# A change to a kernel

A Trainium2 kernel in raw Bass for eight cores. Each change is traced through the code before it is run; then its result is given, and at the end why.

## The inputs

The reference program's inputs, by name, type and shape, before any split over the cores:

~~~text
x: float32 [64, 64, 256]
ctx_2048: float32 [64, 64, 256]
L0_xattn_ln_w: float32 [256]
L0_xattn_ln_b: float32 [256]
L0_xattn_wq: float32 [2048, 256]
L0_xattn_wq_scale: float32 []
L0_xattn_q_in_scale: float32 [256]
L0_xattn_wqx: float32 [2048, 256]
L0_xattn_wqx_scale: float32 []
L0_xattn_qx_in_scale: float32 [256]
L0_xattn_wk: float32 [1024, 256]
L0_xattn_wk_scale: float32 []
L0_xattn_k_in_scale: float32 [256]
L0_xattn_wv: float32 [1024, 256]
L0_xattn_wv_scale: float32 []
L0_xattn_v_in_scale: float32 [256]
L0_xattn_w_kv_x: float32 [2048, 256]
L0_xattn_qln_w: float32 [128]
L0_xattn_qln_b: float32 [128]
L0_xattn_kln_w: float32 [128]
L0_xattn_kln_b: float32 [128]
L0_xattn_qxln_w: float32 [128]
L0_xattn_qxln_b: float32 [128]
L0_xattn_kxln_w: float32 [128]
L0_xattn_kxln_b: float32 [128]
L0_xattn_wproj: float32 [256, 4096]
L0_xattn_proj_w_scale: float32 []
L0_xattn_proj_in_scale: float32 []
L0_xattn_proj_smooth: float32 [4096]
L0_ffn_gate_w: float32 [8, 256]
L0_ffn_w1: float32 [8, 256, 176]
L0_ffn_w3: float32 [8, 256, 176]
L0_ffn_w2: float32 [8, 176, 256]
L0_ffn_sw1: float32 [256, 352]
L0_ffn_sw3: float32 [256, 352]
L0_ffn_sw2: float32 [352, 256]
~~~

## The kernel

This version passes the check below. Parts that the changes do not touch are left out, as marked.

~~~python
from contextlib import ExitStack
import concourse.bass as bass
from concourse import mybir
F32 = mybir.dt.float32
F16 = mybir.dt.float16
BF16 = mybir.dt.bfloat16
U16 = mybir.dt.uint16
ALU = mybir.AluOpType
ACT = mybir.ActivationFunctionType
AX = mybir.AxisListType
P = 128
H = 256
KC = H // P
NH, G = 16, 8
E, I, SI = 8, 176, 352
# ... lines 16 to 19 left out
BLK = 512
# ... lines 21 to 50 left out
def bass_xattn_moe(nc, x, cond, w_blocks, kv_blocks, proj_blocks, w1T, w3T, w2, gateT, vecs, out):
    es = ExitStack()
    with es:
        def sb(name, shape, dt=F32):
            return es.enter_context(nc.sbuf_tensor(name, shape, dt))
        def sem(name):
            return es.enter_context(nc.semaphore(name))
# ... lines 58 to 89 left out
        zln = sb("zln", [P, H])
        zT = sb("zT", [P, KC, P])
        condT = sb("condT", [P, KC, P])
        xs = sb("xs", [P, 4, KC, P], BF16)
        xm = sb("xm", [P, 4, KC, P], BF16)
        xq = sb("xq", [P, 4, KC, P], BF16)
        xp = sb("xp", [P, 4, 2, KC, P], F16)
        raw = sb("raw", [P, 2, 12, P])
        stats = sb("stats", [P, 2, 12, 6])
        st_a = sb("st_a", [P, 12])
        st_b = sb("st_b", [P, 12])
        minus_mean = sb("minus_mean", [P, 2, 12])
        shift = sb("shift", [P, 2, 12])
        rstd = sb("rstd", [P, 2, 12])
        qkT = sb("qkT", [P, 12, P])
        vals = sb("vals", [P, 4, BLK])
        smax = sb("smax", [P, 8])
        shifted = sb("shifted", [P, 8, 64])
        ex = sb("ex", [P, 8, 64])
# ... lines 109 to 115 stand in the diff
        x1 = sb("x1", [P, H])
        x1keep = sb("x1keep", [P, H])
        f_stat = sb("f_stat", [P, 6])
        f_mv = sb("f_mv", [P, 2])
        f_r = sb("f_r", [P, 1])
        xn = sb("xn", [P, H])
        xnT = sb("xnT", [P, 2, KC, P])
        g_col = sb("g_col", [P, 8])
        g_sh = sb("g_sh", [P, E])
        g_ex = sb("g_ex", [P, E])
        g_sc = sb("g_sc", [P, E])
        g_gt = sb("g_gt", [P, E, E])
        g_eq = sb("g_eq", [P, E, E])
        g_rank = sb("g_rank", [P, E])
        g_sel = sb("g_sel", [P, E])
        comb = sb("comb", [P, E])
        rest = sb("rest", [P, E])
        comb3 = sb("comb3", [P, 4, 32], BF16)
        combT = sb("combT", [P, P], BF16)
        combs = sb("combs", [P, 2 * NU, P])
        th = sb("th", [P, DEPTH, 2, P])
# ... lines 137 to 143 stand in the diff
        s_wkv = [sem(f"wkv_in{i}") for i in range(4)]
        s_wp = [sem(f"wproj_in{j}") for j in range(4)]
        s_up = sem("wup_in")
        in_abs_ready, abs_turned, peak_spread = sem("in_abs_ready"), sem("abs_turned"), sem("peak_spread")
        const_step = sem("const_step")
        tab_step = sem("tab_step")
        pad_zeroed = sem("pad_zeroed")
        apart = sem("apart")
        x_in, c_in, r_in, out_sent = sem("x_in"), sem("cond_in"), sem("res_in"), sem("out_sent")
        z_transposed, c_transposed = sem("z_transposed"), sem("cond_transposed")
        proj_done, qk_transposed, scores_done = sem("proj_done"), sem("qk_transposed"), sem("scores_done")
        p_transposed, pv_done, o_done = sem("p_transposed"), sem("pv_done"), sem("o_done")
        xn_transposed, gate_done, comb_transposed = sem("xn_transposed"), sem("gate_done"), sem("comb_transposed")
        spread_done, up_done, down_done = sem("spread_done"), sem("up_done"), sem("down_done")
        zT_ready, condT_ready, raw_ready, v_ready = sem("zT_ready"), sem("condT_ready"), sem("raw_ready"), sem("v_ready")
        qkT_ready, exp_done, pT_ready, cat_scaled = sem("qkT_ready"), sem("exp_done"), sem("pT_ready"), sem("cat_scaled")
        xnT_ready, gexp_done, combT_ready = sem("xnT_ready"), sem("gate_exp_done"), sem("combT_ready")
        combs_ready, tanh_done = sem("combs_ready"), sem("tanh_done")
        first_in = sem("first_in")
        ln1_step, xqkv_step, xx_step = sem("ln1_step"), sem("xqkv_step"), sem("xx_step")
# ... lines 164 to 169 left out
        def by(per, t, k):
            return max(0, min(per * t + k, per * TILES))
        def has(t, j=0):
            return 0 <= 4 * t + j < QUADS
        def ffn(t):
            return 0 <= t < TILES
        def in_drain(f):
            return f >= TILES - 2
        def last_tile(f):
            return f == TILES - 1
        def ups(f, j, place):
            if not ffn(f):
                return ()
            return (UP_AT_LAST if last_tile(f) else UP_AT_DRAIN if in_drain(f) else UP_AT).get((j, place), ())
        def gates(f, j, place):
            if not ffn(f):
                return ()
            return (GATE_AT_LAST if last_tile(f) else GATE_AT_DRAIN if in_drain(f) else UP_AT).get((j, place), ())
        def tanhs(f, j, place):
            if not ffn(f):
                return ()
            return (TANH_AT_LAST if last_tile(f) else TANH_AT_DRAIN if in_drain(f) else UP_AT).get((j, place), ())
        def earlier(u):
            return u + DEPTH * ((NU - 1 - u) // DEPTH)
        def downs(f, j, place):
# ... lines 195 to 202 stand in the diff
            banks = (V_BANK, P_BANK[1], P_BANK[0], H_BANK) if last_tile(f) else (H_BANK, *P_BANK) if in_drain(f) else (H_BANK,)
            return bank[banks[u % len(banks)]]
        def run(eng, step):
            for j in (0, 1, 2, 3):
                step(-1, j)
            for t in range(TILES + 2):
                for j in range(4):
                    step(t, j)
        def spread_to(f, q, a, b):
            where = (T_BANK[0], S_BANK, T_BANK[1], T_BANK[0]) if last_tile(f) else (T_BANK[0], Y_BANK, T_BANK[0], T_BANK[0])
            return bank[where[q]][:, P * a:P * b]
        block = es.enter_context(nc.Block())
        @block.sync
        def _(sp):
            sp.dma_start(xin[:, :], x[0:P, :]).then_inc(x_in, 16)
            sp.dma_start(vec[:, :], vecs).then_inc(s_vec, 16)
            def load_kv(h):
                for v in range(2):
                    sp.dma_start(w_kv[:, h, v, :, :], kv_blocks[2 * h + v, :, :].rearrange("p (c n) -> p c n", c=KC))\
# ... lines 222 to 260 left out
        def _(pool):
            done = [0]
            def made(instruction):
                instruction.then_inc(const_step, 1)
                done[0] += 1
                pool.wait_ge(const_step, done[0])
# ... lines 267 to 272 left out
            made(pool.memset(minus_half[:, :], -0.5))
            load_attn(0, 0)
            load_attn(0, 1)
            def identity(m):
                made(pool.memset(m[:, :], 0.0))
                made(pool.affine_select(out=m[:, :], in_=m[:, :], compare_op=ALU.not_equal, fill=1.0, base=0,
                                        pattern=[[-1, P]], channel_multiplier=1))
            identity(ident)
            def expert_band(q):
                rows = expert_rows[32 * q:32 * q + 32, :]
                made(pool.affine_select(out=rows, in_=rows, compare_op=ALU.is_ge, fill=0.0, base=0,
                                        pattern=[[1, 2 * NU * P]], channel_multiplier=-I))
                made(pool.affine_select(out=rows, in_=rows, compare_op=ALU.is_ge, fill=0.0, base=I - 1,
                                        pattern=[[-1, 2 * NU * P]], channel_multiplier=I))
            def setup_later(t, j):
                if (t, j) == (-1, 0):
                    made(pool.memset(eps_head[:, :, :], P * EPS))
                    load_attn(0, 2)
                    load_attn(0, 3)
                if (t, j) == (-1, 1):
                    for blk in range(4):
                        load_attn(1, blk)
                if (t, j) == (-1, 2):
                    load_attn(2, 1)
                    load_attn(2, 2)
# ... lines 298 to 305 stand in the diff
                if (t, j) == (0, 2):
                    load_proj(2)
                    load_proj(3)
                if (t, j) == (0, 3):
                    made(pool.memset(expert_rows[:, :], 1.0))
                    expert_band(0)
                if (t, j) == (1, 0):
                    pool.wait_ge(ln1_pow, by(2, t + 1, 2))
                    identity(ident16)
                    expert_band(1)
                if (t, j) == (1, 1):
                    pool.wait_ge(p_ready, by(4, t, j))
                    expert_band(2)
                if (t, j) == (1, 2):
                    made(pool.memset(tri[:, :, :], 1.0))
                    pool.wait_ge(p_ready, by(4, t, j))
                    made(pool.affine_select(out=tri[:, :, :], in_=tri[:, :, :], compare_op=ALU.is_ge, fill=0.0, base=-1,
                                            pattern=[[1, E], [-1, E]], channel_multiplier=0))
                    made(pool.memset(comb3[:, :, :], 0.0))
                    made(pool.memset(comb3[:, 0, E:NE], 0.5))
# ... lines 326 to 329 left out
            def step(t, j):
# ... lines 331 to 347 left out
                if has(t, j):
# ... lines 349 to 351 left out
                    t2, j2 = back(t, j, 2)
                    pool.wait_ge(xhat_ready, by(4, t2, j2 + 1))
                    pool.wait_ge(xhat_act, by(4, t2, j2 + 1))
# ... lines 355 to 379 left out
                t1, j1 = back(t, j, 1)
                if has(t1, j1):
                    pool.wait_ge(exp_done, by(4, t1, j1 + 1))
                    pool.wait_ge(soft_step, by(16, t1, 4 * j1 + 4))
                    t2, j2 = back(t, j, 2)
                    pool.wait_ge(p_transposed, by(4, t2, j2 + 1))
# ... lines 386 to 403 left out
        def _(act):
            act.wait_ge(const_step, 1)
            act.activation(g_ex[:, :], minus_half[:, 0:E], ACT.Exp)
            act.wait_ge(tab_step, 1)
            def step(t, j):
                b = j % 2
                t1, j1 = back(t, j, 1)
                t2, j2 = back(t, j, 2)
                cross1 = j1 >= 2
                def evac_T(blk):
                    ln = (V_KXLN if cross1 else V_KLN) if blk == 0 else (V_QXLN if cross1 else V_QLN)
                    act.wait_ge(qk_transposed, by(12, t1, 3 * j1 + blk + 1))
                    if blk == 0:
                        act.wait_ge(scores_done, by(4, t2, j2 + 1))
                    tb = T_BANK[blk % 2]
                    act.activation(qkT[:, 4 * blk:4 * blk + 4, :].rearrange("p a b -> p (a b)"), bank[tb][:, :],
                                   ACT.Identity, scale=ln_scale[:, (ln - V_QLN) // 2:(ln - V_QLN) // 2 + 1],
                                   bias=vec[:, ln + 1:ln + 2]).then_inc(qkT_ready, 1)
                def evac_raw(blk):
                    act.wait_ge(proj_done, by(16, t, 4 * j + blk + 1))
                    act.wait_ge(qk_transposed, by(12, t2, 3 * j2 + blk + 1))
                    act.activation(raw[:, b, 4 * blk:4 * blk + 4, :].rearrange("p a b -> p (a b)"),
                                   bank[P_BANK[blk % 2]][:, :], ACT.Copy).then_inc(raw_ready, 1)
                def evac_values():
# ... lines 428 to 434 stand in the diff
                    if q == 0:
                        act.wait_ge(act_ready, by(NU, t - 3, NU))
                    n = min(4, 2 * NU - 4 * q)
                    act.wait_ge(spread_done, by(NB, t - 2, q + 1))
                    act.activation(combs[:, 4 * q:4 * q + n, :].rearrange("p c n -> p (c n)"),
                                   spread_to(t - 2, q, 0, n), ACT.Copy).then_inc(combs_ready, 1)
# ... lines 441 to 452 stand in the diff
                    f = t - 2
                    for u in tanhs(f, j, place):
                        act.wait_ge(up_done, by(NU, f, u + 1))
                        if u >= DEPTH:
                            act.wait_ge(gated, by(14, f, 2 * (u - DEPTH) + 1))
                        else:
                            act.wait_ge(gated, by(14, f - 1, 2 * earlier(u) + 1))
                        act.activation(th[:, u % DEPTH, :, :].rearrange("p c n -> p (c n)"), up_bank(f, u)[:, 0:256], ACT.Tanh,
                                       scale=0.5).then_inc(tanh_done, 1)
                if has(t, j):
                    evac_raw(0)
                if has(t1, j1):
                    evac_T(0)
                if has(t, j):
                    evac_raw(1)
                if has(t1, j1):
                    evac_T(1)
                if has(t, j):
                    evac_raw(2)
                if has(t1, j1):
                    evac_T(2)
                if ffn(t - 2) and not last_tile(t - 2) and j == 1:
                    spread_out(1)
                tanh("early")
                if ffn(t - 1) and j == 3:
                    act.wait_ge(xn_transposed, by(1, t - 1, 1))
                    act.wait_ge(up_done, by(NU, t - 3, NU))
                    act.activation(xnT[:, (t - 1) % 2, :, :].rearrange("p c n -> p (c n)"), bank[T_BANK[0]][:, 0:H],
                                   ACT.Copy).then_inc(xnT_ready, 1)
# ... lines 482 to 491 stand in the diff
                    act.wait_ge(xqkv_step, by(8, t, 1))
                    for c in range(KC):
                        last = act.activation(zT[:, c, :], bank[T_BANK[0]][:, c * P:c * P + P], ACT.Identity,
                                              scale=vec[:, V_LNW + c:V_LNW + c + 1], bias=vec[:, V_LNB + c:V_LNB + c + 1])
                    last.then_inc(zT_ready, 1)
                if has(t) and j == 0:
                    act.wait_ge(c_transposed, by(1, t, 1))
                    act.wait_ge(proj_done, by(16, t - 1, 16))
                    act.activation(condT[:, :, :].rearrange("p c n -> p (c n)"), bank[T_BANK[0]][:, 0:H],
                                   ACT.Copy).then_inc(condT_ready, 1)
                if j == 0:
                    scale_cat(0)
# ... lines 504 to 510 stand in the diff
                    act.activation(ex[:, :, :], shifted[:, :, :], ACT.Exp, scale=SCALE).then_inc(exp_done, 1)
                if j > 0:
                    evac_values()
                if j > 0:
                    scale_cat(0)
                if last_tile(t - 2) and j == 0:
                    spread_out(0)
                    spread_out(1)
                    spread_out(2)
                tanh("mid")
                if ffn(t - 2) and not last_tile(t - 2) and j == 0:
                    spread_out(0)
                if j == 0:
                    evac_values()
                if ffn(t - 1) and j == 3:
                    act.wait_ge(gate_step, by(17, t - 1, 2))
                    act.activation(g_ex[:, :], g_sh[:, :], ACT.Exp).then_inc(gexp_done, 1)
                if ffn(t - 2) and not last_tile(t - 2) and j == 1:
# ... lines 529 to 541 stand in the diff
        def _(dve):
            dve.memset(w_up[:, :, :, FI:256 * NU], 0.0).then_inc(pad_zeroed, 1)
            dve.memset(w_down[96:128, 2 * NU - 1, :], 0.0).then_inc(pad_zeroed, 1)
            in_scales = vec[:, V_IN:V_IN + 8].rearrange("p (a c) -> p a c", c=KC)
            def peaks():
                dve.wait_ge(s_vec, 16)
                dve.tensor_reduce(in_abs[:, :], in_scales, AX.X, ALU.max, apply_absolute_value=True).then_inc(in_abs_ready, 1)
                dve.reciprocal(inv_in[:, :], vec[:, V_IN:V_IN + 8])
                dve.reciprocal(inv_smooth[:, :], vec[:, V_SMOOTH:V_SMOOTH + 32])
                dve.tensor_scalar(ln_scale[:, :], vec[:, V_QLN:V_QLN + 8:2], float(P) ** 0.5, None, ALU.mult)
                dve.tensor_tensor(out_scale[:, :], vec[:, V_PW:V_PW + 1], vec[:, V_PI:V_PI + 1], ALU.mult).then_inc(tab_step, 1)
                dve.wait_ge(abs_turned, 1)
                dve.tensor_reduce(peak_row[:, :], bank[S_BANK][0:4, 0:P], AX.X, ALU.max).then_inc(tab_step, 1)
                dve.wait_ge(tab_step, 2)
                dve.tensor_copy(peak_rows[:, :], peak_row[:, :].broadcast_to([4, P])).then_inc(tab_step, 1)
            def tables():
                dve.wait_ge(peak_spread, 1)
                dve.tensor_scalar(in_peak[:, :], bank[S_BANK][:, P:P + 4], 1e-30, None, ALU.max).then_inc(tab_step, 1)
                dve.wait_ge(tab_step, 4)
# ... lines 561 to 569 left out
                dve.wait_ge(const_step, 4)
# ... lines 571 to 616 left out
            def step(t, j):
                b = j % 2
                t1, j1 = back(t, j, 1)
                t2, j2 = back(t, j, 2)
                t3, j3 = back(t, j, 3)
# ... lines 622 to 625 left out
                if has(t3, j3):
                    t4, j4 = back(t, j, 4)
                    clip, binade, magic, push, pull = quantise(
                        quant_step, t3, cat[:, :, :].rearrange(flat), catm[:, :, :].rearrange(flat),
                        catq[:, :, :].rearrange(flat), 20, 5 * j3,
                        lambda: dve.wait_ge(o_done, by(4, t4, j4 + 1)))
                def head_stats(blk):
# ... lines 633 to 635 left out
                    if blk == 0:
                        dve.wait_ge(rstd_step, by(44, t2, 11 * j2 + 11))
# ... lines 638 to 649 left out
                def finish(f):
# ... lines 651 to 654 left out
                    dve.tensor_tensor(yout[:, :], bank[Y_BANK][:, 0:H], (x1 if last_tile(f) else x1keep)[:, :], ALU.add)\
# ... lines 656 to 661 left out
                sc = bank[S_BANK][:, :].rearrange("p (g t) -> p g t", t=64)
# ... lines 663 to 692 left out
                    whole = "p a b c -> p (a b c)"
                    xclip, xbinade, xmagic, xpush, xpull = quantise(
                        xqkv_step, t + 1, xs[:, 0:3].rearrange(whole), xm[:, 0:3].rearrange(whole),
                        xq[:, 0:3].rearrange(whole), 8, 1, nothing)
                if has(t) and j == 0:
                    xclip, xbinade, xmagic, xpush, xpull = quantise(
                        xx_step, t, xs[:, 3].rearrange(flat), xm[:, 3].rearrange(flat),
                        xq[:, 3].rearrange(flat), 8, 1, nothing)
                    xhi, xlo = split_input(xx_step, t, (TX,))
                yhi = ylo = nothing
                if has(t) and has(t + 1) and j == 3:
                    yhi, ylo = split_input(xqkv_step, t + 1, (TQ, TK, TV))
                due = ffn(t - 2) and j == 0
                def rank_greater():
                    if due:
                        dve.wait_ge(gate_step, by(17, t - 2, 5))
                        dve.tensor_tensor(g_gt[:, :, :], sc_f, sc_e, ALU.is_gt).then_inc(gate_step, 1)
                def rank_equal():
                    if due:
# ... lines 712 to 718 stand in the diff
                    if due:
                        dve.wait_ge(gate_step, by(17, t - 2, 8))
                        dve.tensor_tensor(g_gt[:, :, :], g_gt[:, :, :], g_eq[:, :, :], ALU.add).then_inc(gate_step, 1)
                def rank_sum():
                    if due:
                        dve.wait_ge(gate_step, by(17, t - 2, 9))
                        dve.tensor_reduce(g_rank[:, :], g_gt[:, :, :], AX.X, ALU.add).then_inc(gate_step, 1)
                def select():
                    if due:
                        dve.wait_ge(gate_step, by(17, t - 2, 10))
                        dve.scalar_tensor_tensor(g_sel[:, :], g_rank[:, :], 1.5, g_sc[:, :], ALU.is_lt,
                                                 ALU.mult).then_inc(gate_step, 1)
                def select_sum():
                    if due:
                        dve.wait_ge(gate_step, by(17, t - 2, 11))
                        dve.tensor_reduce(g_col[:, 3:4], g_sel[:, :], AX.X, ALU.add).then_inc(gate_step, 1)
                def select_inverse():
                    if due:
                        dve.wait_ge(gate_step, by(17, t - 2, 12))
# ... lines 738 to 742 left out
                def weights_high():
                    if due:
                        dve.wait_ge(gate_step, by(17, t - 2, 14))
                        dve.wait_ge(comb_transposed, by(1, t - 3, 1))
                        dve.tensor_copy(comb3[:, 0, 0:E], comb[:, :]).then_inc(gate_step, 1)
                def weights_rest():
                    if due:
                        dve.wait_ge(gate_step, by(17, t - 2, 15))
                        dve.tensor_tensor(rest[:, :], comb[:, :], comb3[:, 0, 0:E], ALU.subtract).then_inc(gate_step, 1)
                def weights_middle():
                    if due:
                        dve.wait_ge(gate_step, by(17, t - 2, 16))
                        dve.tensor_copy(comb3[:, 1, 0:E], rest[:, :]).then_inc(gate_step, 1)
                def weights_low():
                    if due:
                        dve.wait_ge(gate_step, by(17, t - 2, 17))
                        dve.tensor_tensor(comb3[:, 2, 0:E], rest[:, :], comb3[:, 1, 0:E], ALU.subtract).then_inc(comb3_ready, 1)
                rank_greater()
                rank_equal()
                if has(t3, j3):
                    dve.wait_ge(cat_scaled, by(8, t3, 2 * j3 + 2))
# ... lines 764 to 796 left out
                if has(t1, j1):
                    dve.wait_ge(scores_done, by(4, t1, j1 + 1))
                    dve.tensor_reduce(smax[:, :], sc, AX.X, ALU.max).then_inc(soft_step, 1)
                weights_middle()
                if has(t1, j1):
                    dve.wait_ge(soft_step, by(16, t1, 4 * j1 + 1))
                    dve.wait_ge(exp_done, by(4, t2, j2 + 1))
# ... lines 804 to 830 left out
                if has(t1, j1):
                    dve.wait_ge(exp_done, by(4, t1, j1 + 1))
                    dve.wait_ge(p_ready, by(4, t2, j2 + 1))
# ... lines 834 to 842 left out
                if has(t1, j1):
                    dve.wait_ge(soft_step, by(16, t1, 4 * j1 + 3))
# ... lines 845 to 867 left out
                if has(t3, j3):
                    dve.wait_ge(o_done, by(4, t3, j3 + 1))
                    if j3 == 0:
                        dve.wait_ge(r_in, by(16, t3, 16))
                    else:
                        dve.wait_ge(o_added, by(4, t3, j3))
                    if j3 == 3:
                        dve.wait_ge(x1_kept, by(1, t3 - 1, 1))
                    dst = x1 if j3 == 3 else xres
                    dve.scalar_tensor_tensor(dst[:, :], bank[S_BANK][:, 0:H], out_scale[:, :], xres[:, :],
# ... lines 878 to 887 left out
        def _(pe):
            pe.wait_ge(const_step, 3)
            def transposes(dst, src, n):
                for i in range(n):
                    last = nc.tensor.transpose(bank[dst][:, i * P:i * P + P], src(i), ident[:, :])
                return last
            pe.wait_ge(in_abs_ready, 1)
            nc.tensor.transpose(bank[S_BANK][0:4, 0:P], in_abs[:, :], ident[:, :]).then_inc(abs_turned, 1)
            pe.wait_ge(tab_step, 3)
            nc.tensor.matmul(bank[S_BANK][:, P:P + 4], peak_rows[:, :], ident[0:4, 0:4], start=True, stop=True)\
              .then_inc(peak_spread, 1)
            def step(t, j):
                b = j % 2
                t1, j1 = back(t, j, 1)
                t2, j2 = back(t, j, 2)
                t3, j3 = back(t, j, 3)
                cross = j >= 2
                def transpose_qk(blk):
                    pe.wait_ge((xhat_ready, xhat_act, xhat_pool)[blk], by(4, t1, j1 + 1))
                    if blk == 0:
                        pe.wait_ge(qkT_ready, by(12, t2, 3 * j2 + 3))
                        if has(t + 1) and j == 3:
                            pe.wait_ge(zT_ready, by(1, t + 1, 1))
                        if ffn(t - 2) and j == 0:
                            pe.wait_ge(xnT_ready, by(1, t - 2, 1))
                        if ffn(t - 2) and j == 1:
                            pe.wait_ge(combs_ready, by(NB, t - 2, 1))
                        if ffn(t - 2) and j == 2:
                            pe.wait_ge(combs_ready, by(NB, t - 2, 3))
                        if ffn(t - 2) and j == 3:
                            pe.wait_ge(combs_ready, by(NB, t - 2, 4))
# ... lines 919 to 925 stand in the diff
                    by_head = tb[:, :].rearrange("p (g b h s) -> p g h b s", g=2, b=2, h=2)
                    for i in range(4):
                        dst = tb[:, i * P:i * P + P] if blk == 0 else by_head[:, i // 2, i % 2]
                        last = nc.tensor.transpose(dst, raw[:, 1 - b, 4 * blk + i, :], ident[:, :])
                    last.then_inc(qk_transposed, 1)
                def project(blk):
                    if blk == 0:
                        pe.wait_ge(raw_ready, by(12, t1, 3 * j1 + 3))
                        if j == 0 and t == 0:
                            pe.wait_ge(first_in, 8)
                        elif j == 0:
                            pe.wait_ge(xqkv_step, by(8, t, 8))
                        if j == 2:
                            pe.wait_ge(condT_ready, by(1, t, 1))
                    elif blk == 1:
                        if (t, j) == (0, 0):
                            pe.wait_ge(first_in, 16)
                        if j == 2:
                            pe.wait_ge(xx_step, by(8, t, 8))
                        pe.wait_ge(v_ready, by(4, t1, j1 + 1))
                    else:
                        pe.wait_ge(raw_ready, by(12, t, 3 * j + blk - 1))
                    if (t, j, blk) == (0, 0, 3):
                        pe.wait_ge(first_in, 24)
                    dst = bank[P_BANK[blk % 2]][:, :]
                    if cross and blk in (0, 3):
                        if t == 0:
                            pe.wait_ge(s_wkv[2 * (j - 2) + blk // 3], 16)
                        for c in range(KC):
                            last = nc.tensor.matmul(dst, condT[:, c, :], w_kv[:, j - 2, blk // 3, c, :],
                                                    start=(c == 0), stop=(c == KC - 1))
                    else:
                        ty = {0: TK, 3: TV}.get(blk, TX if cross else TQ)
                        i = attn_block(j, blk)
                        if t == 0:
                            pe.wait_ge(s_attn[i], 16)
                        for c in range(KC):
                            for part in range(2):
# ... lines 964 to 981 stand in the diff
                    if last_tile(fu):
                        pe.wait_ge(xnT_ready, by(1, fu, 1))
                        if u in (1, 2, 3):
                            pe.wait_ge(gated, by(14, fu - 1, (12, 10, 14)[u - 1]))
                        elif u > 3:
                            pe.wait_ge(gated, by(14, fu, 2 * (u - 3)))
                    elif u == 0:
                        pe.wait_ge(gate_step, by(17, fu, 2))
                    elif in_drain(fu) and u == 1:
                        pe.wait_ge(raw_ready, by(12, TILES - 1, 12))
                    elif in_drain(fu) and u == 2:
                        pe.wait_ge(v_ready, by(4, TILES - 1, 4))
                    else:
                        pe.wait_ge(gated, by(14, fu, 2 * (u - 2 if in_drain(fu) else u)))
                    for w in range(2):
                        for ch in range(2):
                            dst = up_bank(fu, u)[:, 256 * w + P * ch:256 * w + P * ch + P]
                            at = 256 * u + P * ch
                            for c in range(KC):
                                last = nc.tensor.matmul(dst, w_up[:, w, c, at:at + P], xnT[:, fu % 2, c, :],
                                                        start=(c == 0), stop=(c == KC - 1))
                    last.then_inc(up_done, 1)
                def down(fu, u):
                    pe.wait_ge(act_ready, by(NU, fu, u + 1))
                    if u == 0 and last_tile(fu):
                        pe.wait_ge(out_ready, by(1, fu - 1, 1))
                    elif u == 0:
                        pe.wait_ge(combs_ready, by(NB, fu, 2))
                    for ch in range(2):
                        last = nc.tensor.matmul(bank[Y_BANK][:, 0:H], act_ff[:, u % DEPTH, ch, :], w_down[:, 2 * u + ch, :],
                                                start=(u == 0 and ch == 0), stop=(u == NU - 1 and ch == 1))
                    last.then_inc(down_done, 1)
# ... lines 1014 to 1025 stand in the diff
                        pe.wait_ge(combs_ready, by(NB, t - 2, 1))
                        pe.wait_ge(qkT_ready, by(12, t1, 3 * j1 + 3))
                    elif q == 3:
                        pe.wait_ge(combs_ready, by(NB, t - 2, 1 if last_tile(t - 2) else 3))
                        pe.wait_ge(qkT_ready, by(12, t1, 3 * j1 + 3))
                        if has(t + 1):
                            pe.wait_ge(zT_ready, by(1, t + 1, 1))
                    for i in range(4 * q, min(4 * q + 4, 2 * NU)):
                        last = nc.tensor.matmul(spread_to(t - 2, q, i % 4, i % 4 + 1),
                                                expert_rows[:, P * i:P * i + P], combT[:, :], start=True, stop=True)
                    last.then_inc(spread_done, 1)
                def feed(place):
                    for u in ups(t - 2, j, place):
                        up(u)
                    for u in downs(t - 2, j, place):
                        down(t - 2, u)
                if (t, j) == (2, 1):
                    pe.wait_ge(s_wd, 32)
                if (t, j) == (1, 3):
# ... lines 1045 to 1051 stand in the diff
                if has(t1, j1):
                    transpose_qk(0)
                if has(t, j):
                    project(1)
                if has(t1, j1):
                    transpose_qk(1)
                if has(t, j):
                    project(2)
                if has(t1, j1):
                    transpose_qk(2)
                feed("early")
                if ffn(t - 1) and j == 3:
                    pe.wait_ge(ln2_step, by(3, t - 1, 3))
                    pe.wait_ge(combs_ready, by(NB, t - 2, NB))
                    pe.wait_ge(qkT_ready, by(12, t1, 3 * j1 + 3))
                    transposes(T_BANK[0], lambda i: xn[:, i * P:i * P + P], 2).then_inc(xn_transposed, 1)
                if has(t2, j2):
                    pe.wait_ge(p_ready, by(4, t2, j2 + 1))
                    pe.wait_ge(qkT_ready, by(12, t1, 3 * j1 + 2))
                    transposes(T_BANK[1], lambda i: probs[:, i, :], 4).then_inc(p_transposed, 1)
                if has(t1, j1):
                    pe.wait_ge(qkT_ready, by(12, t1, 3 * j1 + 3))
                    t4, j4 = back(t, j, 4)
# ... lines 1075 to 1083 stand in the diff
                    pe.wait_ge(qkT_ready, by(12, t1, 3 * j1 + 3))
                    transposes(T_BANK[0], lambda i: zln[:, i * P:i * P + P], 2).then_inc(z_transposed, 1)
                if has(t, j):
                    project(3)
                if has(t) and j == 0:
                    pe.wait_ge(c_in, by(16, t, 16))
                    pe.wait_ge(qkT_ready, by(12, t1, 3 * j1 + 3))
# ... lines 1091 to 1097 stand in the diff
                        pe.wait_ge(gated, by(14, t - 2, 14))
                    for c in range(KC):
                        end = nc.tensor.matmul(logits(t - 1), xnT[:, (t - 1) % 2, c, :], w_gate[:, c, :],
                                                start=(c == 0), stop=(c == KC - 1))
                    end.then_inc(gate_done, 1)
                if ffn(t - 2) and j == 3:
                    feed("end")
# ... lines 1105 to 1117 stand in the diff
                        pe.wait_ge(s_wp[j3], 16)
                    pe.wait_ge(soft_step, by(16, t1, 4 * j1 + 2))
                    for i in range(8):
                        last = nc.tensor.matmul(bank[S_BANK][:, 0:H], catq[:, i, :], w_proj[:, 8 * j3 + i, :],
                                                start=(i == 0), stop=(i == 7))
                    last.then_inc(o_done, 1)
                if ffn(t - 2) and j == 0:
                    spread(0)
                    spread(1)
                    if last_tile(t - 2):
                        spread(2)
# ... lines 1129 to 1136 stand in the diff
    import numpy as np
    import concourse.bacc as bacc
    from concourse.bass_utils import run_bass_kernel_spmd
    pre = "L0_xattn_"
    ff = "L0_ffn_"
    a = {k: np.asarray(v) for k, v in a.items()}
    def turned(w):
        return np.ascontiguousarray(w.T)
    def inner(w, s):
        return np.ascontiguousarray(np.concatenate([np.transpose(w, (1, 0, 2)).reshape(H, E * I), s], axis=1))
    def column(v):
        return v.reshape(-1, P).T
    def spread(v):
        return np.broadcast_to(v.reshape(1, 1), (P, 1))
    names = ["q_in_scale", "k_in_scale", "v_in_scale", "qx_in_scale", "ln_w", "ln_b", "qln_w", "qln_b", "kln_w", "kln_b",
             "qxln_w", "qxln_b", "kxln_w", "kxln_b", "proj_smooth"]
    scalars = ["wq_scale", "wk_scale", "wv_scale", "wqx_scale", "proj_w_scale", "proj_in_scale"]
    vecs = np.ascontiguousarray(np.concatenate([column(a[pre + n]) for n in names] + [spread(a[pre + n]) for n in scalars],
                                               axis=1))
# ... lines 1156 to 1183 left out
~~~

## The check

Each version is built for the chip and then run in the instruction-level simulator with its race detector on. The run must end, and the outputs must be finite and agree with the reference within bounds. A version can fail by a data race, a semaphore race, a deadlock, NaN or inf, wrong values, a read of memory that it has not written, or a refusal by the build. The simulator fills memory that was never written with NaN and refuses most reads of bytes that still belong to an earlier tile. The race detector takes semaphore waits and drains, with what follows from them, as order. Queue order serves between TensorE's matmuls and transposes, except in the row-tile case below; on another engine it does not order a compute instruction's write after an earlier compute instruction's read, whatever the distance. It also counts as data races, when nothing orders them, two engines on one PSUM bank and 32-partition quadrant, reads included; two matmuls from different row tiles of one tiling mode into one bank and quadrant; and two Pool instructions in which different Q7 cores both read or both write the same 16 partitions, the cores being counted from each operand's start partition. A wait on an engine's compute instruction covers its earlier compute instructions. Most reads of SBUF or PSUM bytes last written under another tensor's name are refused, padding included.

## Change 1, to the kernel above

~~~diff
--- before.py
+++ after.py
@@ -109,7 +109,7 @@
         rsum = sb("rsum", [P, 8])
         rinv = sb("rinv", [P, 8])
         probs = sb("probs", [P, 4, P])
-        pT = sb("pT", [P, 4, 2, P])
+        pT = sb("pT", [P, 4, P])
         cat = sb("cat", [P, 8, P], BF16)
         catm = sb("catm", [P, 8, P], BF16)
         catq = sb("catq", [P, 8, P], BF16)
@@ -137,7 +137,8 @@
         gu = sb("gu", [P, DEPTH, 2, P])
         act_ff = sb("act_ff", [P, DEPTH, 2, P])
         yout = sb("yout", [P, H])
-        bank = [es.enter_context(nc.psum_tensor(f"bank{i}", [P, 512], F32)) for i in range(8)]
+        banks = es.enter_context(nc.psum_tensor("bank", [P, 8, 512], F32))
+        bank = [banks[:, i, :] for i in range(8)]
         P_BANK, T_BANK, S_BANK, V_BANK, H_BANK, Y_BANK = (0, 1), (2, 3), 4, 5, 6, 7
         s_vec, s_wd, s_wg = sem("vec_in"), sem("wdown_in"), sem("wgate_in")
         s_attn = [sem(f"wattn_in{i}") for i in range(12)]
@@ -195,8 +196,9 @@
             if not ffn(f):
                 return ()
             return (DOWN_AT_LAST if last_tile(f) else DOWN_AT_DRAIN if in_drain(f) else DOWN_AT).get((j, place), ())
-        def values_bank(t, half):
-            return bank[Y_BANK if half and t < 2 else V_BANK]
+        VALUE_BANKS = (T_BANK[1], V_BANK)
+        def value_head(lc):
+            return banks[:, T_BANK[1]:V_BANK + 1:V_BANK - T_BANK[1], 64 * lc:64 * lc + 64]
         def logits(f):
             return bank[S_BANK][:, 0:E] if last_tile(f) else bank[H_BANK][:, 256:256 + E]
         def up_bank(f, u):
@@ -298,8 +300,6 @@
                 if (t, j) == (-1, 3):
                     load_attn(3, 1)
                     load_attn(3, 2)
-                if (t, j) == (0, 0):
-                    made(pool.memset(pT[:, :, :, :], 0.0))
                 if (t, j) == (0, 1):
                     load_proj(0)
                     load_proj(1)
@@ -428,7 +428,7 @@
                     if not has(t, j):
                         return
                     act.wait_ge(proj_done, by(16, t, 4 * j + 4))
-                    act.wait_ge(pv_done, by(8, t - 1, 2 * j + 2))
+                    act.wait_ge(pv_done, by(4, t - 1, j + 1))
                     sc = sigma[:, TV:TV + 1] if j < 2 else 1.0
                     act.activation(vals[:, j, :], bank[P_BANK[1]][:, :], ACT.Copy, scale=sc).then_inc(v_ready, 1)
                 def spread_out(q):
@@ -441,12 +441,12 @@
                 def scale_cat(half):
                     if not has(t2, j2):
                         return
-                    act.wait_ge(pv_done, by(8, t2, 2 * j2 + half + 1))
+                    act.wait_ge(pv_done, by(4, t2, j2 + 1))
                     t3, j3 = back(t, j, 3)
                     act.wait_ge(quant_step, by(20, t3, 5 * j3 + 5))
                     for i in range(4):
                         lc = 4 * half + i
-                        last = act.activation(cat[:, lc, :], values_bank(t, half)[:, i * P:i * P + P], ACT.Copy,
+                        last = act.activation(cat[:, lc, :].rearrange("p (b s) -> p b s", b=2), value_head(lc), ACT.Copy,
                                               scale=inv_smooth[:, 8 * j2 + lc:8 * j2 + lc + 1])
                     last.then_inc(cat_scaled, 1)
                 def tanh(place):
@@ -482,10 +482,8 @@
                 if has(t2, j2):
                     act.wait_ge(p_transposed, by(4, t2, j2 + 1))
                     t3, j3 = back(t, j, 3)
-                    act.wait_ge(pv_done, by(8, t3, 2 * j3 + 2))
-                    tb = bank[T_BANK[1]][:, :].rearrange("p (g n) -> p g n", g=4)
-                    act.activation(pT[0:64, :, 0, :], tb[0:64], ACT.Copy)
-                    act.activation(pT[64:128, :, 1, :], tb[64:128], ACT.Copy).then_inc(pT_ready, 1)
+                    act.wait_ge(pv_done, by(4, t3, j3 + 1))
+                    act.activation(pT[:, :, :].rearrange("p g n -> p (g n)"), bank[T_BANK[1]][:, :], ACT.Copy).then_inc(pT_ready, 1)
                 if has(t + 1) and j == 2:
                     act.wait_ge(z_transposed, by(1, t + 1, 1))
                     act.wait_ge(xx_step, by(8, t, 1))
@@ -504,7 +502,7 @@
                 if ffn(t - 2) and j == 0:
                     act.wait_ge(comb_transposed, by(1, t - 2, 1))
                     act.wait_ge(spread_done, by(NB, t - 3, NB))
-                    act.activation(combT[:, :], bank[T_BANK[1]][:, 0:64].bitcast(BF16), ACT.Copy).then_inc(combT_ready, 1)
+                    act.activation(combT[:, :], bank[T_BANK[0]][:, 0:64].bitcast(BF16), ACT.Copy).then_inc(combT_ready, 1)
                 if has(t1, j1):
                     act.wait_ge(soft_step, by(16, t1, 4 * j1 + 2))
                     act.wait_ge(p_ready, by(4, t2, j2 + 1))
@@ -529,13 +527,13 @@
                     spread_out(2)
                 if ffn(t - 2) and j == (1 if last_tile(t - 2) else 2):
                     spread_out(3)
+                scale_cat(1)
                 if has(t, j):
                     act.wait_ge(rstd_step, by(44, t, 11 * j + 11))
                     for h in range(4, 8):
                         last = act.activation(raw[:, b, h, :], raw[:, b, h, :], ACT.Identity, scale=rstd[:, b, h:h + 1],
                                               bias=shift[:, b, h:h + 1])
                     last.then_inc(xhat_act, 1)
-                scale_cat(1)
                 tanh("late")
             run(act, step)
         @block.vector
@@ -712,7 +710,7 @@
                         dve.tensor_tensor(g_eq[:, :, :], sc_f, sc_e, ALU.is_equal).then_inc(gate_step, 1)
                 def rank_before():
                     if due:
-                        dve.wait_ge(const_step, 18)
+                        dve.wait_ge(const_step, 17)
                         dve.wait_ge(gate_step, by(17, t - 2, 7))
                         dve.tensor_tensor(g_eq[:, :, :], g_eq[:, :, :], tri[:, :, :], ALU.mult).then_inc(gate_step, 1)
                 def rank_ahead():
@@ -919,7 +917,7 @@
                         if has(t) and j == 1:
                             pe.wait_ge(condT_ready, by(1, t, 1))
                     elif blk == 1:
-                        pe.wait_ge(pT_ready, by(4, t3, j3 + 1))
+                        pe.wait_ge(cat_scaled, by(8, t3, 2 * j3 + 2))
                     else:
                         pe.wait_ge(qkT_ready, by(12, t1, 3 * j1 + 1))
                     tb = bank[T_BANK[blk % 2]]
@@ -964,18 +962,15 @@
                                 last = nc.tensor.matmul(dst, xp[:, ty, part, c, :], w_attn[:, i, c, :],
                                                         start=(c == 0 and part == 0), stop=(c == KC - 1 and part == 1))
                     last.then_inc(proj_done, 1)
-                def values(half):
-                    if half == 0:
-                        pe.wait_ge(pT_ready, by(4, t2, j2 + 1))
-                        pe.wait_ge(v_ready, by(4, t2, j2 + 1))
-                        pe.wait_ge(cat_scaled, by(8, t3, 2 * j3 + 2))
-                    else:
-                        pe.wait_ge(cat_scaled, by(8, t2, 2 * j2 + (0 if t < 2 else 1)))
-                    for i in range(2):
-                        g = 2 * half + i
-                        last = nc.tensor.matmul(values_bank(t, half)[:, 256 * i:256 * i + 256], vals[:, j2, g * P:g * P + P],
-                                                pT[:, g, :, :].rearrange("p b (h s) -> p h b s", h=2),
-                                                start=True, stop=True)
+                def values():
+                    pe.wait_ge(pT_ready, by(4, t2, j2 + 1))
+                    pe.wait_ge(v_ready, by(4, t2, j2 + 1))
+                    pe.wait_ge(cat_scaled, by(8, t3, 2 * j3 + 2))
+                    for g in range(4):
+                        for s in range(2):
+                            rows = slice(64 * s, 64 * s + 64)
+                            last = nc.tensor.matmul(bank[VALUE_BANKS[s]][:, P * g:P * g + P], vals[rows, j2, g * P:g * P + P],
+                                                    pT[rows, g, :], start=True, stop=True)
                     last.then_inc(pv_done, 1)
                 def up(u):
                     fu = t - 2
@@ -1014,12 +1009,6 @@
                 def spread(q):
                     if q == 0:
                         pe.wait_ge(combT_ready, by(1, t - 2, 1))
-                        pe.wait_ge(qkT_ready, by(12, t1, 3 * j1 + 3))
-                        pe.wait_ge(xnT_ready, by(1, t - 2, 1))
-                        if has(t):
-                            pe.wait_ge(condT_ready, by(1, t, 1))
-                    elif q == 1 and t == 2:
-                        pe.wait_ge(cat_scaled, by(8, 1, 4))
                     elif q == 1 and not last_tile(t - 2):
                         pe.wait_ge(out_ready, by(1, t - 3, 1))
                     elif q == 2 and not last_tile(t - 2):
@@ -1045,7 +1034,7 @@
                     pe.wait_ge(s_wg, 16)
                 if (t, j) == (2, 0):
                     pe.wait_ge(s_up, 32)
-                    pe.wait_ge(const_step, 18)
+                    pe.wait_ge(const_step, 17)
                     pe.wait_ge(pad_zeroed, 2)
                 if has(t, j):
                     project(0)
@@ -1075,9 +1064,10 @@
                     pe.wait_ge(o_added, by(4, t4, j4 + 1))
                     for g in range(4):
                         for bt in range(2):
-                            last = nc.tensor.matmul(bank[S_BANK][:, P * g + 64 * bt:P * g + 64 * bt + 64],
-                                                    qkT[:, 4 + 2 * g + bt, :],
-                                                    qkT[:, g, 64 * bt:64 * bt + 64], start=True, stop=True)
+                            for h in range(2):
+                                last = nc.tensor.matmul(bank[S_BANK][64 * h:64 * h + 64, P * g + 64 * bt:P * g + 64 * bt + 64],
+                                                        qkT[:, 4 + 2 * g + bt, 64 * h:64 * h + 64],
+                                                        qkT[:, g, 64 * bt:64 * bt + 64], start=True, stop=True)
                     last.then_inc(scores_done, 1)
                 if has(t + 1) and j == 2:
                     pe.wait_ge(ln1_step, by(3, t + 1, 3))
@@ -1091,7 +1081,7 @@
                     transposes(T_BANK[0], lambda i: cin[:, i * P:i * P + P], 2).then_inc(c_transposed, 1)
                 feed("fill")
                 if has(t2, j2):
-                    values(0)
+                    values()
                 if ffn(t - 1) and j == 3:
                     pe.wait_ge(xnT_ready, by(1, t - 1, 1))
                     if not last_tile(t - 1):
@@ -1105,13 +1095,14 @@
                 feed("mid")
                 if ffn(t - 2) and j == 0:
                     pe.wait_ge(comb3_ready, by(1, t - 2, 1))
-                    pe.wait_ge(pT_ready, by(4, t2, j2 + 1))
-                    nc.tensor.transpose(bank[T_BANK[1]][:, 0:64].bitcast(BF16), comb3[:, :, :].rearrange("p a b -> p (a b)"),
+                    pe.wait_ge(qkT_ready, by(12, t1, 3 * j1 + 3))
+                    pe.wait_ge(xnT_ready, by(1, t - 2, 1))
+                    if has(t):
+                        pe.wait_ge(condT_ready, by(1, t, 1))
+                    nc.tensor.transpose(bank[T_BANK[0]][:, 0:64].bitcast(BF16), comb3[:, :, :].rearrange("p a b -> p (a b)"),
                                         ident16[:, :]).then_inc(comb_transposed, 1)
                 if ffn(t - 2) and not last_tile(t - 2) and j == 1:
                     spread(2)
-                if has(t2, j2) and j == 3:
-                    values(1)
                 if has(t3, j3):
                     pe.wait_ge(quant_step, by(20, t3, 5 * j3 + 5))
                     if t3 == 0:
@@ -1129,8 +1120,6 @@
                         down(t - 3, NU - 1)
                 if ffn(t - 2) and j == (1 if last_tile(t - 2) else 2):
                     spread(3)
-                if has(t2, j2) and j != 3:
-                    values(1)
                 feed("late")
             run(pe, step)
 def kernel(**a):
~~~

### Trace

1. The hunks, in order.
- `pT` shrinks to `[P, 4, P]`.
- One PSUM tensor `banks` of `[P, 8, 512]` replaces eight, and `bank[i]` becomes a view.
- `values_bank` becomes `VALUE_BANKS = (3, 5)` and `value_head(lc)`.
- The Pool memset of `pT` goes.
- `evac_values` waits on `pv_done` at 4 per tile.
- `scale_cat` does the same and reads two banks.
- The `pT` copy becomes one instruction.
- `combT` is read from bank 2.
- `scale_cat(1)` moves ahead of the `xhat_act` activations.
- `const_step` 18 becomes 17 in two places.
- `transpose_qk(1)` waits on `cat_scaled`.
- `values()` becomes eight K=64 matmuls.
- `spread` loses waits.
- Scores become M=64 matmuls.
- The comb transpose goes to bank 2 with the moved waits, and both `values(1)` calls go.

2. PSUM size and views. 8 x 512 x 4 bytes is 16 KiB per partition, the whole of PSUM. Each `banks[:, i, :]` is one 2 KiB bank, so no matmul output crosses a bank. All accesses use the tensor name `bank`, so no bytes change names.

3. Does the value layout match? Old columns for head `lc = 2g + h` were `(b, s)`. The new matmul for batch half `s` writes bank 3 or 5 at `P*g`, with columns `(h, token)`, so head `lc` starts at 128g + 64h = 64·lc. `value_head` slices 3:6:2, giving banks 3 and 5, columns 64·lc to 64·lc+64, shape `[P, 2, 64]`. It goes to `cat[:, lc, :]` viewed as b=2. For lc=5: g=2, h=1, column 320. It matches. The old product had zeros off the diagonal, so dropping them keeps the sum.

4. Are the K=64 operands legal? `vals[rows]` and `pT[rows]` both start at partition 0 or 64. Row tile 0 always writes bank 3 and row tile 64 always bank 5, so no two row tiles of this mode share a bank and quadrant. Each matmul has `start=True` and nothing accumulates, so clearing bits is harmless. Matmuls complete in program order by the Trainium skill's TensorE page, so `pv_done` on the last covers all eight.

5. Scores. With h=0 and h=1 the outputs sit on partitions 0 to 63 and 64 to 127, with K=128. These are column tiles of the same row position. Together they write exactly what one M=128 matmul wrote.

6. Is `pT` written in full? The activation covers `(g n)` = 512 columns on 128 partitions from bank 3, which four transposes filled. The memset is not needed. The rewrite waits on `pv_done` of the previous quad, so the matmuls have finished reading it.

7. Constants. `minus_half` is 1, `ident` 2 and 3, `eps_head` 4. Those match the waits 1, 3 and 4. Formerly `pT` was 5; then came expert memset 6, band 0 at 7-8, `ident16` 9-10, band 1 11-12, band 2 13-14, `tri` 15-16 and `comb3` 17-18. The last is now 17, and both printed waits say 17. `comb3[:, 3]` stays zero, so rows 96 to 127 of `expert_rows` carry no weight.

8. Bank 3 in a middle step n (n = 4t + j). `transpose_qk(1)` waits `cat_scaled` by(8, t3, 2*j3+2), so both halves of quad n-3 have been read. Probability transposes wait for `qkT_ready` of block 1. `values()` waits for `pT_ready`, so ACT has finished reading bank 3. `scale_cat(0)` and `(1)` then read banks 3 and 5, and PE does not touch bank 3 before the next `transpose_qk(1)`. Bank 5 is guarded by `cat_scaled` in `values()`. For n=2, t3 is negative and the count clamps to 0, correctly.

9. Bank 3 at the drain. At n = QUADS+1, `has(t1, j1)` is false and `has(t2, j2)` true, so `transpose_qk(1)` and its wait are skipped. Are the probability transposes into bank 3 ordered after `scale_cat(1)` of quad QUADS-2, run in ACT's step QUADS? The direct waits are `p_ready` and `qkT_ready`. `exp_done` behind `p_ready` lies after `scale_cat(0)`, which at j=0 precedes the exponent, but before `scale_cat(1)`. So these two do not close it.

10. Can something else on PE close it? `feed("early")` precedes the transposes. A `down(…, 0)` there or earlier waits `combs_ready` by(NB, fu, 2), given by `spread_out(1)` in ACT's step (TILES, 1), after all of step (TILES, 0). A later `up` waiting on `gated` from a late tanh also would. The tables `UP_AT_DRAIN`, `TANH_AT_DRAIN` and `DOWN_AT_DRAIN` are left out, so this edge is neither shown nor refuted. It stays the one open risk.

11. Last tile. `spread(2)` writes bank 3 at t = TILES+1. It follows `combT_ready` of that step, given by ACT after `scale_cat(1)` of (TILES, 1). `up(0)` into bank 5 waits `xnT_ready` of the last tile, from ACT's step (TILES, 3). Both are ordered.

12. Bank 2. The comb transpose waits for all of t1's `qkT_ready`, `xnT_ready` and, if `has(t)`, `condT_ready`. `spread(0)` overwrites bank 2 only after `combT_ready`, which holds the moved waits with it. `transpose_qk(0)` at j=1 waits `combs_ready` 1. Bank 7 no longer holds values, so at t=2 `spread(1)` needs only by(1, -1, 1) = 0.

13. Deadlock. ACT at j=0 runs `condT`, `scale_cat(0)`, then `combT`. PE issues the cond transposes, then `values()`, then the comb transpose, in matching order. `values()` needs `cat_scaled` only from the previous step. `transpose_qk(1)` needs `scale_cat(1)` of ACT's step n-1. Its printed predecessors, such as `spread_out(3)`, depend on PE's step n-1. No printed cycle appears. `cat_scaled` still rises by two per quad and `pv_done` by one, matching 8 and 4 per tile.

14. ACT reading two banks in one instruction: the Trainium skill's page of advanced details says trn2 allows reading several PSUM banks with one instruction. The partition comes from dim 0, and the bank step is 1024 elements within the partition.

15. Weighing. Layout, counts and bank hand-offs agree in the fill and steady steps. The riskiest new access is ACT's read of bank 3 in `scale_cat(1)`. `pe.wait_ge(cat_scaled, by(8, t3, 2 * j3 + 2))` closes it in the steps up to QUADS, but not in step QUADS+1, where closure hangs on unprinted drain tables. If that edge is missing, the failure is a data race. No printed line establishes a certain fault, so a pass is the likelier forecast.

Verdict before the run: it passes the check (chance of passing: 64 in 100).

### Result

The version failed with a data race.

~~~text
PsumBankConflict: PSUM bank conflict (core 0): PE WRITE(bank) and the earlier Activation READ(bank) both use PSUM bank 3, partitions 0-31, and nothing orders them: the earlier instruction is Activation instruction #373 and engine PE is only synchronized with Activation instructions through #367.
Prior Instruction I-1580 : ACT Activation out=[dt.bfloat16@cat_set+896:[[1024, 128], [1, 128]]] in=[dt.float32@bank_set+1984:[[4096, 128], [1024, 2], [1, 64]], 0, dt.float32@inv_smooth_set+23:[[32, 128], [1, 1]], 0] func=ActivationFunctionType.Copy  update:S[cat_scaled]++1
Current Instruction I-4661 :  PE Matmult wait:S[qkT_ready]>=48 out=[dt.float32@bank_set+1536:[[4096, 128], [1, 128]]] in=[dt.float32@ident_set:[[128, 128], [1, 128]], dt.float32@probs_set:[[512, 128], [1, 128]]] start_tensor_calc=True stop_tensor_calc=True is_transpose=True tile_size=(128, 128) tile_position=(0, 0) 
~~~

## Trying a fix

Step 9 found it. Activation #373 reads head 7 of quad 14 (`cat` +896, `inv_smooth` +23); I-4661 transposes `probs` into bank 3 behind `qkT_ready>=48`, PE reaching only #367. The transposes need their own `cat_scaled` wait, since `transpose_qk(1)` is skipped there.

~~~diff
--- before.py
+++ after.py
@@ -1058,4 +1058,5 @@
                     pe.wait_ge(p_ready, by(4, t2, j2 + 1))
                     pe.wait_ge(qkT_ready, by(12, t1, 3 * j1 + 2))
+                    pe.wait_ge(cat_scaled, by(8, t3, 2 * j3 + 2))
                     transposes(T_BANK[1], lambda i: probs[:, i, :], 4).then_inc(p_transposed, 1)
                 if has(t1, j1):
~~~

For quad 15's transposes the new wait asks for a `cat_scaled` count of 30, which `scale_cat(1)` of quad 14 supplies one step earlier. In earlier steps `transpose_qk(1)` already waits for the same count, so nothing changes there. The new risk is a drain deadlock through the unprinted feed tables, or a second race in another bank hidden by the first. Both look small, because the later users of banks 3 and 5 have printed waits. Chance of passing: 87 in 100.

The patched version passed the check.

The run confirms that the one added wait clears the reported pair, that no other fault then shows, and that the drain does not deadlock; the patched version was not run on a chip. The patch cures the fault. Where `has(t1, j1)` holds, `transpose_qk(1)` already asks for the same count. In step QUADS+1 `values()` also asks for that count, but only after the transposes. The patch therefore moves that wait ahead of them in PE's queue. An `else` branch beside `transpose_qk(1)` could hold the wait instead (not run).

## Why change 1 failed

The deciding rule is the check's: two engines on one PSUM bank and 32-partition quadrant need an order between them, reads included. The Trainium skill's PSUM page says that such an overlap raises `PSUM_COLLISION` and spoils reads, and an early transpose would overwrite unread values. A chip is exposed to harm whenever the timing overlaps (not run).

Before the change `scale_cat` never read bank 3, because the values lay in `V_BANK` and `Y_BANK`. ACT read that bank for the `pT` copy, and `values(0)` waited for `pT_ready` in the previous step, ahead of these transposes in PE's queue. Its other reads there ahead of these transposes had waits as well: `evac_T(1)` through `qkT_ready`, and the `combT` copy through `combT_ready` in `spread(0)`.

The trace in hindsight. Step 9 found the very pair: PE's step QUADS+1 against `scale_cat(1)` of quad QUADS-2. The error came afterwards. Step 10 looked for an incidental edge through `feed("early")`, and step 15 let its mere possibility outweigh a guard visibly skipped: "a pass is the likelier forecast". The assumption, never supported, was that feed-forward work would happen to wait on ACT late enough.

With `TILES` unspecified, the step index could still be written as QUADS+1, so no number was missing for the suspicion. Steps 3, 7 and 13 hold on layout, counts and deadlock, and the patched version passed with those parts of the change in place.

To carry over. When a change makes a PSUM bank hold data for a later reader, check each write to that bank in the drain steps, where a guard inside `if has(t1, j1)` is skipped but a write under `if has(t2, j2)` still runs. A missing direct wait should not be presumed covered by unrelated work.
